# A change to a kernel

A Trainium2 kernel in raw Bass. Each change is traced through the code before it is run; then its result is given, and at the end why.

## The inputs

From the reference program:

~~~python
kernel_name = 'mk_decoder_preln_d4_seqx_r8_9bbc5f'
~~~

The reference program's inputs, by name, type and shape:

~~~text
x: float32 [8, 128, 128]
ctx_2048: float32 [8, 120, 256]
mask_BxS2_if0: int32 [8, 120]
mask_BxS2_ik0: int32 [8, 120]
L0_attn_W_Q: float32 [128, 128]
L0_attn_W_K: float32 [128, 128]
L0_attn_W_V: float32 [128, 128]
L0_attn_W_O: float32 [128, 128]
L0_xattn_W_in: float32 [128, 128]
L0_xattn_b_in: float32 [128]
L0_xattn_g_res: float32 [128]
L0_xattn_g_init: float32 [256]
L0_ffn_gate_w: float32 [128, 8]
L0_ffn_gate_b: float32 [8]
L0_ffn_w1: float32 [8, 128, 512]
L0_ffn_b1: float32 [8, 512]
L0_ffn_w2: float32 [8, 512, 128]
L0_ffn_b2: float32 [8, 128]
L1_attn_ln1_g: float32 [128]
L1_attn_ln1_b: float32 [128]
L1_attn_ln2_g: float32 [128]
L1_attn_ln2_b: float32 [128]
L1_attn_W1: float32 [128, 512]
L1_attn_b1: float32 [512]
L1_attn_W2: float32 [512, 128]
L1_attn_b2: float32 [128]
L1_xattn_b: float32 [1]
L1_ffn_router_w: float32 [8, 128]
L1_ffn_router_b: float32 [8]
L1_ffn_lang_w: float32 [4, 128]
L1_ffn_lang_b: float32 [4]
L1_ffn_w1: float32 [8, 128, 512]
L1_ffn_b1: float32 [8, 512]
L1_ffn_w2: float32 [8, 512, 128]
L1_ffn_b2: float32 [8, 128]
L2_attn_W_in: float32 [128, 512]
L2_attn_conv_w: float32 [4, 256, 256]
L2_attn_conv_b: float32 [256]
L2_attn_W_x: float32 [256, 96]
L2_attn_W_dt: float32 [64, 256]
L2_attn_b_dt: float32 [256]
L2_attn_A_log: float32 [256, 16]
L2_attn_D: float32 [256]
L2_attn_W_out: float32 [256, 128]
L2_xattn_Wq: float32 [128, 1024]
L2_xattn_Wkv: float32 [256, 2048]
L2_xattn_null_kv: float32 [2, 64]
L2_xattn_Wout: float32 [1024, 128]
L2_xattn_ln_scale: float32 [128]
L2_xattn_ln_bias: float32 [128]
L2_ffn_shared_w1: float32 [256, 128]
L2_ffn_shared_w2: float32 [128, 256]
L2_ffn_expert_w1: float32 [8, 256, 128]
L2_ffn_expert_w2: float32 [8, 128, 256]
L2_ffn_router_w: float32 [8, 128]
L2_ffn_ln_gamma: float32 [128]
L2_ffn_ln_beta: float32 [128]
L3_attn_w_qkv: float32 [128, 384]
L3_attn_w_out: float32 [128, 128]
L3_xattn_W_in: float32 [128, 128]
L3_xattn_b_in: float32 [128]
L3_xattn_g_res: float32 [128]
L3_xattn_g_init: float32 [256]
L3_ffn_Wg: float32 [128, 8]
L3_ffn_bg: float32 [8]
L3_ffn_W1: float32 [8, 128, 512]
L3_ffn_b1: float32 [8, 512]
L3_ffn_W2: float32 [8, 512, 128]
L3_ffn_b2: float32 [8, 128]
~~~

## The kernel

This version passes the check below. Parts that the changes do not touch are left out, as marked.

~~~python
from contextlib import ExitStack
import numpy as np
import concourse.bass as bass
from concourse import mybir
F32 = mybir.dt.float32
F32R = mybir.dt.float32r
BF16 = mybir.dt.bfloat16
I32 = mybir.dt.int32
U16 = mybir.dt.uint16
ACT = mybir.ActivationFunctionType
ALU = mybir.AluOpType
AX = mybir.AxisListType
P = 128
B, S, D = 8, 128, 128
TOK = B * S
M, CTX = 120, 256
LN_EPS = 1e-5
HALF = 512
DEPOOL_EPS = 0.001
NEG = -1e30
PT0, OB, MB = 4, 6, 7
Q_SCALE = float(1.0 / np.sqrt(8.0))
def spin(k, pe, bank, n):
    for _ in range(n):
        pe.matmul(k.ps[:, bank, 0:P], k.ident, k.ident, start=True, stop=True)
class Signal:
    def __init__(self, sem):
        self.sem, self.total = sem, 0
    def take(self, count):
        base = self.total
        self.total += count
        return Share(self.sem, base)
class Share:
    def __init__(self, sem, base):
        self.sem, self.base = sem, base
    def upto(self, n):
        return self.sem, n + self.base
class Chain:
    def __init__(self, eng, sem):
        self.eng, self.sem, self.base, self.n = eng, sem, 0, 0
        self.i, self.per = None, 0
    def step(self, ins):
        ins.then_inc(self.sem, 1)
        self.n += 1
# ... lines 45 to 50 left out
    def link(self, ins):
        self.step(ins)
        self.settle()
# ... lines 54 to 65 left out
class Norm:
# ... lines 67 to 79 left out
    def normal(self, dve, h):
        k = self.k
        dve.wait_ge(*self.rstd_ready.upto(h + 1))
        for b in range(4 * h, 4 * h + 4):
            dve.tensor_scalar(k.xn[:, b, :], self.src[:, b, :], k.mv[:, b, 0:1], k.rstd[:, b:b + 1],
                              ALU.subtract, ALU.mult).then_inc(self.xn_ready.sem, 1)
    def vector(self, dve, meanwhile=None):
        for h in range(2):
            self.variance(dve, h)
        if meanwhile is not None:
            meanwhile(dve)
        for h in range(2):
            self.normal(dve, h)
# ... lines 93 to 112 left out
    def tensor_half(self, pe, h, bank=None, n=0):
        k = self.k
        for b in range(4 * h, 4 * h + 4):
            spin(k, pe, bank, n)
            pe.wait_ge(*self.norm.xn_ready.upto(b + 1))
            t = pe.transpose(k.ps[:, self.banks[h], b % 4 * P:(b % 4 + 1) * P], k.xn[:, b, :], k.ident)
        t.then_inc(self.turned.sem, 1)
    def tensor(self, pe):
        for h in range(2):
            self.tensor_half(pe, h)
    def scalar_half(self, act, h):
        k = self.k
        act.wait_ge(*self.turned.upto(h + 1))
        src, dst = k.ps[:, self.banks[h], :], k.xnT[:, h * HALF:(h + 1) * HALF]
        if self.padded is not None:
            src, dst = src.rearrange("p (b t) -> p b t", t=P), self.padded[:, 4 * h:4 * h + 4, 3:3 + P]
        act.activation(dst, src, ACT.Identity, scale=self.scale, bias=self.bias).then_inc(self.xT_ready.sem, 1)
    def scalar(self, act):
        for h in range(2):
            self.scalar_half(act, h)
class Attention:
    STEPS = 2 * B
    def __init__(self, k, norm, turn, kind, setup=None, behind=None):
        self.k, self.norm, self.turn, self.kind = k, norm, turn, kind
# ... lines 137 to 141 left out
        self.T = M if kind == "context" else S
# ... lines 143 to 146 left out
        sig = k.sig
        n = self.STEPS
        self.clear = sig["at_clear"].take(1)
# ... lines 150 to 219 left out
    def project(self, pe):
# ... lines 221 to 223 left out
        for h in range(2):
# ... lines 225 to 228 left out
            pe.wait_ge(*self.turn.xT_ready.upto(h + 1))
# ... lines 230 to 242 left out
    def project_half(self, pe, h):
        k = self.k
        at = slice(h * HALF, (h + 1) * HALF)
        q_bank, k_bank, v_bank = (0, 1, MB) if h else (2, 3, OB)
        pe.wait_ge(*self.turn.xT_ready.upto(h + 1))
        if h:
            pe.wait_ge(*self.p_ready.upto(3))
        for w, bank in zip(k.l3_qk, (q_bank, k_bank)):
            pe.matmul(k.ps[:, bank, :], w, k.xnT[:, at], start=True, stop=True).then_inc(self.qk_done.sem, 1)
# ... lines 252 to 255 left out
    def scores(self, pe, s):
# ... lines 257 to 264 left out
        if s == 4 and self.kind == "packed":
            pe.wait_ge(*self.q_ready.upto(2))
# ... lines 267 to 290 left out
    def times_v(self, pe, s):
# ... lines 292 to 294 left out
        if i == 0:
# ... lines 296 to 302 left out
            else:
                pe.wait_ge(*self.turn.xT_ready.upto(1))
# ... lines 305 to 313 left out
    def back(self, pe, b):
# ... lines 315 to 318 left out
        else:
            pe.wait_ge(*self.turn.xT_ready.upto(2))
# ... lines 321 to 339 left out
    def first_parts(self, dve):
        k = self.k
        if self.kind == "packed":
            self.keys_half(dve, 0)
            dve.wait_ge(*self.q_ready.upto(1))
            dve.wait_ge(*self.turned_qk.upto(2))
        else:
            dve.wait_ge(*self.turn.xT_ready.upto(1))
        self.query_key_parts(dve, k.dchain, 0)
        self.key_blocks(dve, 0)
    def vector(self, dve, after, tail=None):
# ... lines 351 to 437 left out
    def turned_weights(self, dve, s):
# ... lines 439 to 443 left out
        dve.tensor_copy(k.pT[s % 2][0:self.T, :, :].rearrange("t h q -> t (h q)")[:, 0:n],
                        k.ps[0:self.T, PT0:PT0 + 2, :].rearrange("t u n -> t (u n)")[:, 0:n]).then_inc(self.pT_ready.sem, 1)
# ... lines 446 to 465 left out
    def pool(self, pool, after, first, then=None):
        k, c = self.k, self.k.pchain
        if self.kind != "rope":
            pool.wait_ge(*self.turn.xT_ready.upto(1))
# ... lines 470 to 479 left out
        t.then_inc(self.clear.sem, 1)
        c.settle()
        pool.wait_ge(*self.kv_ready.upto(1))
        if self.kind == "packed":
            pool.wait_ge(*self.turned_qk.upto(2))
            pool.wait_ge(*self.q_ready.upto(1))
# ... lines 486 to 490 left out
        pool.wait_ge(*self.clear.upto(1))
# ... lines 492 to 509 left out
        pool.wait_ge(*after.xn_ready.upto(4))
# ... lines 511 to 514 left out
    def query_key_parts(self, eng, c, b):
# ... lines 516 to 518 left out
        if b == 4:
            eng.wait_ge(*self.turn.xT_ready.upto(2))
            if self.kind == "packed":
                eng.wait_ge(*self.turned_qk.upto(4))
                eng.wait_ge(*self.q_ready.upto(2))
# ... lines 524 to 526 left out
    def key_blocks(self, eng, b):
        k, p = self.k, b % 2
        hm = k.head_of4 if self.per == 4 else k.head_of2
        high, low = (k.q_high[p], k.q_low[p]) if self.k_all is self.q_all else (k.k_high[:, 0:self.T], k.k_low[:, 0:self.T])
# ... lines 531 to 551 left out
    def scalar(self, act, tail=None):
        if self.kind == "rope":
            self.setup.scalar_index(act)
            self.turn.scalar_half(act, 1)
            for h in range(2):
                self.values(act, h)
            self.setup.scalar_rows(act)
        for s in range(2):
            self.weights(act, s)
        for s in range(2, self.STEPS + 4):
            if s < self.STEPS:
                self.weights(act, s)
            if s == {"rope": None, "packed": 2}.get(self.kind, 3):
                self.turn.scalar_half(act, 1)
            if s == 3 and self.kind == "packed":
                self.queries(act, 1)
                self.values(act, 1)
            if s % 2:
                if s <= self.STEPS + 1:
                    self.outputs(act, (s - 3) // 2)
                if self.proj and s >= 5:
                    self.outputs_turned(act, (s - 5) // 2)
            if tail is not None and s >= self.STEPS - 1:
                tail(act, s - self.STEPS)
    def values(self, act, h):
        k = self.k
        bank = (OB, MB)[h] if self.kind == "packed" else 2 + h
# ... lines 579 to 581 left out
    def queries(self, act, h):
        k = self.k
        act.wait_ge(*self.qk_done.upto(2 * h + 1))
        act.activation(k.q_all[:, h * HALF:(h + 1) * HALF], k.ps[:, 0 if h else 2, :], ACT.Copy, scale=Q_SCALE)\
            .then_inc(self.q_ready.sem, 1)
# ... lines 587 to 597 left out
    def outputs(self, act, b):
# ... lines 599 to 602 left out
        act.activation(k.o_aug, k.ps[:, OB, 0:2 * P], ACT.Copy).then_inc(self.o_ready.sem, 1)
    def outputs_turned(self, act, b):
# ... lines 605 to 608 left out
        act.activation(k.oT, k.ps[:, MB, 2 * P:3 * P], ACT.Copy).then_inc(self.oT_ready.sem, 1)
class Experts:
    def __init__(self, k, norm, turn, kind):
        self.k, self.norm, self.turn, self.kind = k, norm, turn, kind
# ... lines 613 to 619 left out
        else:
            first = ["shared", 0, 1] if kind == "bit" else [0, 1]
            split = 3 if kind == "bit" else 6
# ... lines 623 to 627 left out
        sig = k.sig
# ... lines 629 to 663 left out
    def bank(self, n, j):
# ... lines 665 to 671 left out
    def sync(self, sp, w1, w2, before=()):
# ... lines 673 to 755 left out
    def route_logits(self, pe, h):
        k = self.k
        R = {"gelu": 12}.get(self.kind, 8)
        bank = 6 + h if self.kind == "bit" else 6
        pe.wait_ge(*self.turn.xT_ready.upto(h + 1))
# ... lines 761 to 795 left out
    def layer2(self, pe, n):
# ... lines 797 to 800 left out
        if self.kind == "dense":
            pe.wait_ge(*self.turn.xT_ready.upto(h + 1))
# ... lines 803 to 843 left out
        at = self.order[n][1] * HALF + j * P
        pe.matmul(k.ps[:, 4 + n % 2, j * P:(j + 1) * P], k.xnT[:, at:at + P], k.ident, start=True, stop=False)
    def scalar(self, act, rates=None, beside=None):
        k = self.k
        for n in range(self.items):
            if n == self.second_at + 1:
                self.turn.scalar_half(act, 1)
                if self.kind == "bit":
                    self.exponentials(act, 0, k.logit[:, 0:4, :])
                if self.kind == "gelu":
                    self.exponentials(act, 0, k.lang)
            if n == 3 and self.kind == "gelu":
                self.exponentials(act, 1, k.logit)
                rates(act)
            self.hidden(act, n)
            if self.crosses(n):
                self.highs(act, n)
            if beside is not None:
                beside(act, n)
            if n == 4 and self.kind == "bit":
                self.exponentials(act, 1, k.logit[:, 4:8, :])
            if n == 2 and self.kind == "gate":
                self.exponentials(act, 0, k.logit)
            if self.b2 and n == 3:
                act.wait_ge(*self.w_turned.upto(1))
                act.activation(k.wT_small, k.ps[0:64, 7, 0:P], ACT.Copy).then_inc(self.wT_ready.sem, 1)
# ... lines 870 to 901 left out
    def split_x(self, dve, h):
        dve.wait_ge(*self.turn.xT_ready.upto(h + 1))
        self.split(dve, self.k.dchain, self.k.xnT, self.x_high, self.x_low, h * HALF).then_inc(self.x_split.sem, 1)
    def vector(self, dve, after=None, done=None, last=None):
# ... lines 906 to 946 left out
    def highs(self, act, n):
# ... lines 948 to 950 left out
        for c in (0, 2):
            act.wait_ge(*self.h_ready.upto(4 * n + c + 2))
            act.activation(k.h_high[n % 2][:, c:c + 2, :], k.hT[n % 2][:, c:c + 2, :], ACT.Copy).then_inc(self.high_ready.sem, 1)
    def lows(self, dve, n):
        k, i = self.k, self.place(n)
        before = [m for m in range(n) if self.crosses(m)]
        for c in (0, 2):
# ... lines 958 to 960 left out
            dve.tensor_tensor(k.h_low[(2 * i + c // 2) % 3], k.hT[n % 2][:, c:c + 2, :],
                              k.h_high[n % 2][:, c:c + 2, :].bitcast(F32), ALU.subtract).then_inc(self.low_ready.sem, 1)
    def split_w2(self, dve, chain, e):
# ... lines 964 to 966 left out
        dve.tensor_tensor(k.w2_low[p], k.w2[p], k.w2_high[p].bitcast(F32), ALU.subtract).then_inc(self.w2_split[p].sem, 1)
    def add_across(self, dve, n):
# ... lines 969 to 978 left out
        if not first:
            ins = dve.tensor_tensor(total, total, k.gated, ALU.add)
# ... lines 981 to 989 left out
    def split(self, eng, chain, v, high, low, at):
# ... lines 991 to 996 left out
    def split_w1(self, eng, chain, e):
        k, p = self.k, e % 2
        eng.wait_ge(*self.w1_loaded[p].upto(16 * (e // 2 + 1)))
        self.split(eng, chain, k.w1[p], k.w1_high[p], k.w1_low[p], 0).then_inc(self.w1_split[p].sem, 1)
    def add(self, dve, n, acc):
# ... lines 1002 to 1006 left out
        if self.kind == "dense":
            ins = dve.tensor_tensor(acc[:, 4 * h:4 * h + 4, :], bcast(k.dense_b2, 1, 4),
                                    k.ps[:, 4 + n % 2, :].rearrange("s (b d) -> s b d", d=D), ALU.add)
        elif e == "shared":
            ins = dve.tensor_tensor(acc[:, 4 * h:4 * h + 4, :], acc[:, 4 * h:4 * h + 4, :],
                                    k.ps[:, 4 + n % 2, :].rearrange("s (b d) -> s b d", d=D), ALU.add)
        else:
            for j in range(4):
# ... lines 1015 to 1018 left out
                ins = dve.scalar_tensor_tensor(acc[:, t, :], k.ps[:, self.bank(n, j), j * P:(j + 1) * P],
# ... lines 1020 to 1024 left out
    def route(self, dve):
# ... lines 1026 to 1041 left out
        if self.kind == "gelu":
# ... lines 1043 to 1045 left out
            dve.tensor_tensor(G4, G4, bcast(k.peak[:, :], 2, 4), ALU.subtract).then_inc(self.l_ready.sem, 1)
# ... lines 1047 to 1100 left out
class Depool:
    def __init__(self, k, norm, turn, w_inT, setup=None):
        self.k, self.norm, self.turn, self.w_inT, self.setup = k, norm, turn, w_inT, setup
# ... lines 1104 to 1115 left out
    def tensor_half(self, pe, h):
        k = self.k
        pe.wait_ge(*self.turn.xT_ready.upto(h + 1))
        for b in range(4 * h, 4 * h + 4):
            m = pe.matmul(k.ps[:, self.banks[h], b % 4 * P:(b % 4 + 1) * P], k.xnT[:, b * P:(b + 1) * P], self.w_inT,
                          start=False, stop=True, skip_group_check=True)
        m.then_inc(self.y_done.sem, 1)
# ... lines 1123 to 1160 left out
class Mamba:
    N, K, C = 16, 4, 2
    def __init__(self, k, norm, turn):
        self.k, self.norm, self.turn = k, norm, turn
        sig = k.sig
# ... lines 1166 to 1199 left out
    def tensor(self, pe, beside):
# ... lines 1201 to 1204 left out
        pe.wait_ge(*self.turn.xT_ready.upto(1))
        self.gate_inputs(pe, 0)
        self.convolve(pe, 0, 0)
        pe.wait_ge(*self.turn.xT_ready.upto(2))
# ... lines 1209 to 1232 left out
        for b in range(B):
            if b % 4 == 0:
                pe.wait_ge(*self.yg_ready.upto(2 + b // 4))
            for c in range(2):
                m = pe.matmul(k.ps[:, b // 4, b % 4 * P:(b % 4 + 1) * P], k.yg[:, c, b * P:(b + 1) * P],
# ... lines 1238 to 1245 stand in the diff
        for c in range(2):
            t = pe.transpose(k.ps[:, PT0 + 1, c * P:(c + 1) * P], k.mb_win[:, c * P:(c + 1) * P], k.ident)
# ... lines 1248 to 1304 left out
        at = self.N + s % self.N
# ... lines 1306 to 1322 left out
    def scalar(self, act):
        k = self.k
        self.gates(act, 0)
        self.convolved(act, 0, 0)
        self.gates(act, 1)
        self.convolved(act, 0, 1)
        self.convolved(act, 1, 0)
        self.narrow_in(act, 0)
        self.convolved(act, 1, 1)
        self.softened(act, 0)
        self.narrow_in(act, 1)
        self.softened(act, 1)
        act.wait_ge(*self.started.upto(1))
        self.decay(act, 0)
        self.spread_in(act, 0)
        act.wait_ge(*self.started.upto(2))
        self.decay(act, 1)
        for s in range(self.steps):
            act.wait_ge(*self.scanned.upto(s + 1))
            c, n = s // self.N, s % self.N
            t = act.activation(k.s_lasts[:, c, n, :], self.last_of(s % 2), ACT.Copy)
            if n == self.N - 1:
                t.then_inc(self.lasts_ready.sem, 1)
            if s + 2 < self.steps:
                self.decay(act, s + 2)
            if s + 1 < self.steps:
                self.spread_in(act, s + 1)
            if s == self.N:
                self.sums_out(act)
    def sums_out(self, act):
# ... lines 1353 to 1355 left out
        act.activation(k.yg[:, 0, :], k.ps[:, 4:6, :].rearrange("p a n -> p (a n)"), ACT.Copy).then_inc(self.y_read.sem, 1)
        act.wait_ge(*self.last_summed.upto(1))
        act.activation(k.s_last[:, 0, :], k.s_last[:, 0, :], ACT.Copy, scale=k.cols[:, j:j + 1]).then_inc(self.y_read.sem, 1)
# ... lines 1359 to 1380 left out
    def narrow_in(self, act, h):
        k = self.k
        at = slice(h * HALF, (h + 1) * HALF)
        act.wait_ge(*self.dl_done.upto(h + 1))
        act.activation(k.dlT[:, at], k.ps[0:64, 4 + h, :], ACT.Copy).then_inc(self.dl_ready.sem, 1)
        act.activation(k.bc[:, at], k.ps[64:128, 4 + h, :], ACT.Copy).then_inc(self.bc_rounded.sem, 1)
# ... lines 1387 to 1390 left out
    def spread_in(self, act, s):
        k = self.k
        act.wait_ge(*self.c_done.upto(s + 1))
        if s >= 2:
            act.wait_ge(*self.sc_ready.upto(s - 1))
# ... lines 1396 to 1406 stand in the diff
        self.driven(dve, 1, 0)
        self.rest_of(dve, 1)
        self.driven(dve, 0, 1)
        dve.wait_ge(*self.gate_ready.upto(4))
        for s in range(self.steps):
            dve.wait_ge(*self.b_done.upto(s + 1))
            dbu = k.ps[:, 6 * (s % 2):6 * (s % 2) + 2, :].rearrange("p a n -> p (a n)")
            dve.tensor_tensor(dbu, dbu, k.du[:, s // self.N, :], ALU.mult).then_inc(self.dbu_done.sem, 1)
            if s == 0:
                self.driven(dve, 1, 1)
            dve.wait_ge(*self.dbu_done.upto(s + 1))
            dve.wait_ge(*self.dA_ready.upto(s + 1))
            if s >= 2:
                dve.wait_ge(*self.sc_ready.upto(s - 1))
            dve.tensor_tensor_scan(k.s[s % 2], k.dA[s % 2].rearrange("p b t -> p (b t)"), dbu,
                                   0.0, ALU.mult, ALU.add).then_inc(self.scanned.sem, 1)
            if s == self.N:
                dve.wait_ge(*self.lasts_ready.upto(1))
                self.last_sum(dve, 0).then_inc(self.last_summed.sem, 1)
        self.gated(dve)
        for h in range(2):
            dve.wait_ge(*self.out_done.upto(h + 1))
            c_.link(dve.tensor_tensor(k.x[:, 4 * h:4 * h + 4, :], k.x[:, 4 * h:4 * h + 4, :],
                                      k.ps[:, h, :].rearrange("s (b d) -> s b d", d=D), ALU.add))
            token_stats(k, dve, k.x, range(4 * h, 4 * h + 4))
            after.variance(dve, h)
    def rest_of(self, dve, h):
        k = self.k
        at = slice(h * HALF, (h + 1) * HALF)
# ... lines 1436 to 1439 left out
        k, at = self.k, slice(h * HALF, (h + 1) * HALF)
# ... lines 1441 to 1488 left out
class WideCross:
    H, DH, T = 16, 64, M + 1
    STEPS = 2 * B
    SHARED = 7
    KEYS0, VALUES0 = (2, 3), (OB, PT0 + 1)
    def __init__(self, k, norm, turn):
        self.k, self.norm, self.turn = k, norm, turn
# ... lines 1496 to 1501 stand in the diff
        self.q_ready = sig["wc_q_ready"].take(n)
        self.k_ready = sig["wc_k_ready"].take(n)
# ... lines 1504 to 1515 left out
    def sync(self, sp, null_v):
        k = self.k
        sp.wait_ge(*self.turn.xT_ready.upto(2))
        sp.dma_start(k.wv[M:M + 1, :].rearrange("o (h d) -> o h d", h=self.H), bcast(null_v, 1, self.H))\
            .then_inc(k.loads["null_v"], 16)
    def pool(self, pool, norm, after):
# ... lines 1522 to 1528 stand in the diff
            w = k.pair[s % 2][:, :, 0:self.T]
            pool.tensor_tensor(w, w, bcast(k.rec[s % 2][:, 0:8], 2, self.T), ALU.mult).then_inc(self.pn_ready.sem, 1)
            if s == 12:
                norm.power(pool, 0)
            if s == 13:
# ... lines 1534 to 1545 stand in the diff
                self.project_values(pe, 1, self.VALUES0[1])
            if s == 0:
                pe.wait_ge(*self.v_ready.upto(2))
            if s >= 3 and s % 2:
                self.out(pe, (s - 3) // 2)
            if 0 <= s < self.STEPS:
                self.turn_weights(pe, s, 0)
            if s + 3 < self.STEPS:
# ... lines 1554 to 1580 stand in the diff
        if b == B // 2:
            pe.wait_ge(*self.turn.xT_ready.upto(2))
        if s >= 6 and s % 2 == 0:
            pe.wait_ge(*self.y_ready.upto(b - 2))
# ... lines 1585 to 1591 stand in the diff
            c = 4 * v + j
# ... lines 1593 to 1625 stand in the diff
        k = self.k
        if r == 0:
            pe.wait_ge(*self.pn_ready.upto(s + 1))
            if s:
                pe.wait_ge(*self.pT_ready.upto(s))
        for j in range(4 * r, 4 * r + 4):
            t = pe.transpose(k.ps[0:self.T, PT0 + r, j % 4 * P:(j % 4 + 1) * P], k.pair[s % 2][:, j, 0:self.T], k.ident)
# ... lines 1633 to 1657 left out
    def vector(self, dve, norm, after):
        k = self.k
        self.queries_in(dve, 0)
        for s in range(-2, self.STEPS + 2):
            if s + 2 < self.STEPS:
                self.maxima(dve, s + 2)
            if s >= 3 and s % 2:
                self.collect(dve, (s - 3) // 2)
            if s + 3 < self.STEPS:
                self.queries_in(dve, s + 3)
            if 0 <= s < self.STEPS:
                self.turned(dve, s)
            if s + 2 < self.STEPS:
                self.sums(dve, s + 2)
            if s >= 4 and s % 2 == 0:
                b = (s - 4) // 2
                dve.wait_ge(*self.y_ready.upto(b + 1))
                token_stats(k, dve, k.r, (b,))
            if s == 10:
                norm.variance(dve, 0)
                norm.centre(dve, 0)
            if s == 11:
                norm.add(dve, 0, after)
            if s == 12:
                after.normal(dve, 0)
# ... lines 1683 to 1688 stand in the diff
        dve.wait_ge(*self.q_done.upto(s + 1))
        dve.tensor_scalar(k.qT[:, 4 * v:4 * v + 4, :].rearrange("p c t -> p (c t)"), k.ps[:, self.SHARED, :], 0.125, None,
                          ALU.mult).then_inc(self.q_ready.sem, 1)
# ... lines 1692 to 1703 left out
    def turned(self, dve, s):
# ... lines 1705 to 1708 left out
        dve.tensor_copy(k.wpT[s % 2][0:self.T, :, :].rearrange("t h q -> t (h q)"),
                        k.ps[0:self.T, PT0:PT0 + 2, :].rearrange("t u n -> t (u n)")).then_inc(self.pT_ready.sem, 1)
    def collect(self, dve, b):
        k = self.k
# ... lines 1713 to 1738 stand in the diff
        act.wait_ge(*self.v_done.upto(s + 1))
        act.activation(k.wv[0:M, v * HALF:(v + 1) * HALF], k.ps[0:M, bank, :], ACT.Copy).then_inc(self.v_ready.sem, 1)
# ... lines 1741 to 1785 left out
class Setup:
    def __init__(self, k):
# ... lines 1788 to 1806 left out
        self.ctxT_ready = k.sig["other_xnT_ready"].take(4)
        self.ms_ready = k.sig["su_ms_ready_or_ff_folded"].take(1)
        self.ctxn_ready = k.sig["other_xn_ready"].take(1)
        self.spread_done = t("spread_done", 2)
# ... lines 1811 to 1817 stand in the diff
        k.arrived(pe, "first")
        spin(k, pe, 5, 7)
        k.arrived(pe, "l0")
# ... lines 1821 to 1828 left out
    def scalar_first(self, act):
        k = self.k
        for j in range(2):
# ... lines 1832 to 1836 left out
            act.activation(k.wT[:, 4 * j + a:4 * j + n, :].rearrange("p j e -> p (j e)"), k.ps[:, 6 + j, a * P:n * P],
                           ACT.Copy).then_inc(self.w_ready.sem, 1)
    def scalar_index(self, act):
        k = self.k
        act.wait_ge(*self.idx_turned.upto(1))
        act.activation(k.idxT[0:M, :], k.ps[0:M, 7, 0:B], ACT.Copy).then_inc(self.idxT_ready.sem, 1)
    def vector_first(self, dve):
        k, c = self.k, self.k.dchain
        dve.wait_ge(*self.w_ready.upto(1))
        for j in range(2):
# ... lines 1847 to 1850 left out
            c.step(t) if j == 0 else t.then_inc(self.flipped.sem, 1)
# ... lines 1852 to 1871 left out
    def tensor_rows(self, pe):
        k = self.k
        k.arrived(pe, "rows")
        pe.transpose(k.ps[:, 6, 0:NROWS], k.rows[0:NROWS, :], k.ident[0:NROWS, 0:NROWS]).then_inc(self.small_turned.sem, 1)
        k.arrived(pe, "routers")
        pe.transpose(k.ps[:, 6, P:P + 20], k.router_rows[0:20, :], k.ident[0:20, 0:20]).then_inc(self.small_turned.sem, 1)
    def scalar_rows(self, act):
        k = self.k
        act.wait_ge(*self.small_turned.upto(2))
        act.activation(k.cols[:, :], k.ps[:, 6, 0:NROWS], ACT.Copy).then_inc(self.small_ready.sem, 1)
        act.activation(k.routerT[:, :], k.ps[:, 6, P:P + 20], ACT.Copy).then_inc(self.small_ready.sem, 1)
# ... lines 1883 to 1917 left out
    def pool_counts(self, pool):
# ... lines 1919 to 1922 left out
        pool.tensor_tensor(k.ctx_n[0:M, :, :], k.ctx[0:M, :].rearrange("p (b c) -> p b c", c=CTX)[:, :, 0:D],
                           bcast(k.ctx_ms[0:M, :], 2, D), ALU.mult).then_inc(self.ctxn_ready.sem, 1)
# ... lines 1925 to 1986 left out
    def vector_scaled(self, dve, h):
# ... lines 1988 to 1991 left out
        dve.tensor_tensor(k.r[:, q, :], k.pooled_raw[:, q, :], bcast(k.wide["g_init0"], 1, 4), ALU.mult)\
            .then_inc(self.raw_used.sem, 1)
    def vector_pooled(self, dve, h):
        k, q = self.k, slice(4 * h, 4 * h + 4)
        dve.wait_ge(*self.raw_used.upto(h + 1))
        k.dchain.link(dve.tensor_tensor(k.x[:, q, :], k.x[:, q, :], k.r[:, q, :], ALU.add))
    def pool_pooled(self, pool):
        k = self.k
        pool.wait_ge(*self.raw_used.upto(2))
# ... lines 2001 to 2023 left out
class BitWeights:
# ... lines 2025 to 2028 left out
        self.rounded = t("rounded", 1)
        self.turned = t("turned", 9)
        self.in_sbuf = t("in_sbuf", 9)
    def vector(self, dve):
        k, c = self.k, self.k.dchain
        k.arrived(dve, "bit")
        for j, (raw, n, width) in enumerate(((k.bit_raw1, 18, P), (k.bit_raw2, 9, 2 * P))):
            sc = k.bit_scale[:, 18 * j:18 * j + n]
            c.link(dve.tensor_reduce(sc, raw[:, :, :], AX.X, ALU.add, apply_absolute_value=True))
            c.link(dve.tensor_scalar(sc, sc, 1.0 / width, 1e-5, ALU.mult, ALU.max))
        c.step(dve.tensor_scalar(k.bit_half[:, :], k.bit_scale[:, :], 0.5, None, ALU.mult))
        dve.tensor_scalar(k.bit_mhalf[:, :], k.bit_scale[:, :], -0.5, None, ALU.mult).then_inc(self.scale_ready.sem, 1)
    def pool(self, pool):
        k, c = self.k, self.k.pchain
        pool.wait_ge(*self.scale_ready.upto(1))
        for j, (raw, n, width) in enumerate(((k.bit_raw1, 18, P), (k.bit_raw2, 9, 2 * P))):
            for t in range(n):
# ... lines 2046 to 2050 left out
                if j == 1 and t == n - 1:
                    last.then_inc(self.rounded.sem, 1)
                else:
                    c.link(last)
    def tensor(self, pe):
        k = self.k
        pe.wait_ge(*self.rounded.upto(1))
        for e in range(9):
            if e >= 2:
                pe.wait_ge(*self.in_sbuf.upto(e - 1))
            for c in range(2):
                pe.transpose(k.ps[:, e % 2, c * P:(c + 1) * P], k.bit_raw1[:, 2 * e + c, :], k.ident)
            for c in range(2):
                t = pe.transpose(k.ps[:, e % 2, (2 + c) * P:(3 + c) * P], k.bit_raw2[:, e, c * P:(c + 1) * P], k.ident)
            t.then_inc(self.turned.sem, 1)
    def scalar(self, act):
        k = self.k
        for e in range(9):
            act.wait_ge(*self.turned.upto(e + 1))
            act.activation(k.bit_w1T[:, e * 256:(e + 1) * 256], k.ps[:, e % 2, 0:256], ACT.Copy)
            act.activation(k.bit_w2T[:, e * 256:(e + 1) * 256], k.ps[:, e % 2, 256:512], ACT.Copy)\
                .then_inc(self.in_sbuf.sem, 1)
class Arena:
    def __init__(self, tensor):
        self.tensor, self.at, self.most = tensor, 0, 0
    def take(self, *shape, dtype=F32):
        n = int(np.prod(shape))
        words = n if dtype == F32 else (n + 1) // 2
        v = self.tensor[:, self.at:self.at + words]
        if dtype == BF16:
            v = v.bitcast(BF16)
        self.at += (words + 7) // 8 * 8
        self.most = max(self.most, self.at)
        assert self.at <= self.tensor.shape[1], (self.at, self.tensor.shape)
        if len(shape) == 2:
            v = v.rearrange("p (a b) -> p a b", a=shape[0])
        elif len(shape) == 3:
            v = v.rearrange("p (a b c) -> p a b c", a=shape[0], b=shape[1])
        return v
    def rewind(self, at):
        self.at = at
class Kit:
    def arrived(self, eng, group):
        eng.wait_ge(self.loads[group], 16 * LOADS[group])
# ... lines 2095 to 2102 left out
mb_scanned mb_sc_ready mb_y_done mb_lasts_ready mb_last_summed mb_y_read mb_yg_ready mb_out_done
wc_s_done wc_max_ready wc_p_ready wc_rec_ready wc_pn_ready wc_pt_done wc_pT_ready wc_y_done wc_y_ready
# ... lines 2105 to 2115 stand in the diff
    with ctx:
        k = Kit()
        k.sig = {n: Signal(ctx.enter_context(nc.semaphore(n))) for n in SIGNALS}
        k.loads = {n: ctx.enter_context(nc.semaphore("ld_" + n)) for n in LOADS}
        k.w1_loaded = [Signal(ctx.enter_context(nc.semaphore(f"w1_loaded{p}"))) for p in range(2)]
        k.w2_loaded = [Signal(ctx.enter_context(nc.semaphore(f"w2_loaded{p}"))) for p in range(2)]
# ... lines 2122 to 2125 left out
        preset = ctx.enter_context(nc.semaphore("preset"))
        stored = ctx.enter_context(nc.semaphore("stored"))
        chains = [ctx.enter_context(nc.semaphore(n)) for n in ("vector_chain", "scalar_chain", "pool_chain")]
        k.pooled_ready = k.sig["su_pooled_ready"].take(1)
# ... lines 2130 to 2135 stand in the diff
        k.ident, k.cosT, k.sinT = (early[:, j * P:(j + 1) * P] for j in range(3))
        k.head_of4, k.head_of2 = early[:, 3 * P:3 * P + 4], early[:, 3 * P + 4:3 * P + 6]
        lower = keep.take(64)
        k.lower = lower.rearrange("p (a b) -> p a b", a=8)
        halves = keep.take(3 * P, dtype=BF16)
        k.ident16, k.causal, k.band = (halves[:, j * P:(j + 1) * P] for j in range(3))
        k.x, k.xn, k.r = (keep.take(B, D) for _ in range(3))
# ... lines 2143 to 2153 left out
        k.wide = {n: wide[:, j, :] for j, n in enumerate(WIDE)}
        k.ln1_g, k.ln1_b, k.dense_b2 = k.wide["ln1_g"], k.wide["ln1_b"], k.wide["dense_b2"]
        bias = keep.take(36)
        k.router_b = {"relu": bias[:, 0:8], "gelu": bias[:, 8:16], "gate": bias[:, 16:24], "bit": bias[:, 28:36]}
        k.lang_b = bias[:, 24:28]
        k.wT = keep.take(6, P)
# ... lines 2160 to 2168 stand in the diff
        k.mb_win, k.mb_conv, k.mb_wx, k.wx_all = keep.take(4 * P), keep.take(8, 2 * P), keep.take(2, 96), keep.take(2, P)
        k.mb_wdt, k.mb_wout = keep.take(2 * P)[0:64, :], keep.take(2, D)
        k.a_log, k.a_exp, k.a_neg, k.s_last = keep.take(2, 16), keep.take(2, 16), keep.take(32), keep.take(2, B)
        k.w, k.logit, k.lang, k.lp = keep.take(64), keep.take(B, 8), keep.take(B, 4), keep.take(B, 5)
        k.peak = keep.take(B)
# ... lines 2174 to 2190 stand in the diff
        k.kb_high, k.kb_low = ([rounded.take(4, P) for _ in range(2)] for _ in range(2))
        k.k_high, k.k_low = (rounded.take(P) for _ in range(2))
        k.w1_high, k.w1_low = ([parts[:, (2 * j + p) * HALF:(2 * j + p + 1) * HALF] for p in range(2)] for j in range(2))
        k.x_parts, k.bit_x_parts = ([v[:, j * TOK:(j + 1) * TOK] for j in range(2)] for v in (k.bit_w1T, parts))
        k.p = [work.take(16, P) for _ in range(2)]
        k.pT4 = [work.take(4, P) for _ in range(2)]
# ... lines 2197 to 2199 left out
        at = work.at
# ... lines 2201 to 2208 left out
        k.rows, k.router_rows = k.pT4[1][:, 0, :], k.pT4[1][:, 1, :]
# ... lines 2210 to 2231 left out
        assert work_rounded.at <= after_attention, (work_rounded.at, after_attention)
        k.gated = k.xnT[:, 0:HALF]
        k.sum_wide = k.r[:, :, :].rearrange("p b d -> p (b d)")
        work.rewind(at)
# ... lines 2236 to 2248 stand in the diff
        k.yg = k.du
        k.s, k.sC = [s2[:, c, :] for c in range(2)], [k_sC[:, c, :] for c in range(2)]
        k.dlT = s2[0:64, 0, :]
        k.cb = [k.xnT, k.r[:, :, :].rearrange("p b d -> p (b d)")]
        k.mb_taps = k.mb_conv.rearrange("p n o -> p (n o)")[:, 0:4 * 2 * P].rearrange("p (n o) -> p n o", n=4)
# ... lines 2254 to 2283 left out
        l2_mamba = Mamba(k, n8, t8)
        n9 = Norm(k)
        t9 = Turn(k, n9)
        l2_cross = WideCross(k, n9, t9)
# ... lines 2288 to 2442 left out
        def _(pe):
# ... lines 2444 to 2458 left out
            l1_dense.tensor(pe, beside=lambda pe, n: pe.wait_ge(*l2_mamba.winT_ready.upto(1)) if n < 0 else None)
            pe.wait_ge(*setup.keyrow.upto(1))
            t6.tensor_half(pe, 0)
            l2_mamba.tensor_taps(pe)
            l1_cross.tensor(pe, tail=lambda pe, j: t7.tensor_half(pe, 0) if j == -1 else None)
            spin(k, pe, 1, 3)
            l1_ffn.tensor(pe, tail=lambda pe: t8.tensor_half(pe, 0))
            bits.tensor(pe)
# ... lines 2467 to 2473 stand in the diff
            l2_ffn.tensor(pe, beside=packed_first)
            l3_attn.tensor(pe, tail=depool_first)
            spin(k, pe, 2, 6)
            l3_ffn.tensor(pe, beside=depool_second)
# ... lines 2478 to 2499 left out
        def _(dve):
# ... lines 2501 to 2529 left out
            dense_sums(dve)
            l1_cross.vector(dve, n7, tail=lambda dve, j: l1_ffn.split_x(dve, 0) if j == 0 else None)
# ... lines 2532 to 2538 stand in the diff
            l2_ffn.split_x(dve, 0)
            l2_after.centre(dve, 1)
# ... lines 2541 to 2553 left out
        def _(act):
# ... lines 2555 to 2571 left out
            l2_mamba.scalar_taps(act)
            l1_cross.scalar(act, tail=lambda act, j: t7.scalar_half(act, 0) if j < 0 else None)
            l1_ffn.scalar(act, l2_mamba.scalar_rates)
            t8.scalar_half(act, 0)
            bits.scalar(act)
# ... lines 2577 to 2583 stand in the diff
            l3_attn.scalar(act, tail=depool_copies)
            l3_ffn.scalar(act, beside=lambda act, n: t13.scalar_half(act, 1) if n == 0 else None)
# ... lines 2586 to 2624 left out
~~~

## The check

Each version is built for the chip and then run in the instruction-level simulator with its race detector on. The run must end, and the outputs must be finite and agree with the reference within bounds. A version can fail by a data race, a semaphore race, a deadlock, NaN or inf, wrong values, a read of memory that it has not written, or a refusal by the build. The simulator fills memory that was never written with NaN and refuses most reads of bytes that still belong to an earlier tile. The race detector takes semaphore waits and drains, with what follows from them, as order. Queue order serves between TensorE's matmuls and transposes, except in the row-tile case below; on another engine it does not order a compute instruction's write after an earlier compute instruction's read, whatever the distance. It also counts as data races, when nothing orders them, two engines on one PSUM bank and 32-partition quadrant, reads included; two matmuls from different row tiles of one tiling mode into one bank and quadrant; and two Pool instructions in which different Q7 cores both read or both write the same 16 partitions, the cores being counted from each operand's start partition. A wait on an engine's compute instruction covers its earlier compute instructions. Most reads of SBUF or PSUM bytes last written under another tensor's name are refused, padding included.

## Change 1, to the kernel above

~~~diff
--- before.py
+++ after.py
@@ -1238,8 +1238,8 @@
                               k.mb_wout[:, c, :], start=c == 0, stop=c == 1)
             if b % 4 == 3:
                 m.then_inc(self.out_done.sem, 1)
-        beside.first_keys(pe, 0)
-        beside.first_keys(pe, 1)
+        for c in range(3):
+            beside.first_keys(pe, c)
     def tensor_win(self, pe):
         k = self.k
         k.arrived(pe, "mamba")
@@ -1396,11 +1396,12 @@
         act.activation(k.cb[s % 2], k.ps[:, 2:4, :].rearrange("p a n -> p (a n)"), ACT.Copy).then_inc(self.c_ready.sem, 1)
     def last_of(self, c):
         return self.k.s[c][:, :].rearrange("p (b t) -> p b t", t=S)[:, :, S - 1]
-    def vector(self, dve, after):
+    def vector(self, dve, after, beside):
         k, c_ = self.k, self.k.dchain
         dve.wait_ge(*self.a_exp.upto(1))
         c_.step(dve.tensor_scalar(k.a_neg[:, :], k.a_exp[:, :, :].rearrange("p c n -> p (c n)"), -1.0, None, ALU.mult))
         c_.settle()
+        beside.split_context(dve)
         dve.wait_ge(*self.u_ready.upto(4))
         self.rest_of(dve, 0)
         self.driven(dve, 0, 0)
@@ -1496,6 +1497,7 @@
         sig = k.sig
         n = self.STEPS
         self.clear = sig["wc_clear"].take(1)
+        self.split = sig["su_raw_used_or_wc_split"].take(2)
         self.q_done = sig["wc_q_done"].take(n)
         self.k_done = sig["wc_k_done"].take(n)
         self.v_done = sig["wc_v_done"].take(n)
@@ -1522,7 +1524,9 @@
         k = self.k
         pool.wait_ge(*self.turn.xT_ready.upto(2))
         k.arrived(pool, "null_k")
-        pool.tensor_copy(k.kT[:, :, M], k.null_k[:, 0:1].to_broadcast([P, 8])).then_inc(self.clear.sem, 1)
+        for v, n in zip(k.kT_runs, (7, 6, 3)):
+            t = pool.tensor_copy(v[:, :, M], k.null_k[:, 0:1].to_broadcast([P, 4 * n]))
+        t.then_inc(self.clear.sem, 1)
         norm.pool_bias(pool)
         for s in range(self.STEPS):
             pool.wait_ge(*self.rec_ready.upto(s + 1))
@@ -1534,12 +1538,19 @@
                 after.power(pool, 0)
     def tensor(self, pe):
         k = self.k
+        self.turn.tensor_half(pe, 0)
+        self.first_keys(pe, 3)
+        self.turn.tensor_half(pe, 1)
         pe.wait_ge(*self.turn.xT_ready.upto(1))
-        pe.wait_ge(*self.k_ready.upto(2))
         self.queries(pe, 0)
-        self.project_values(pe, 0, self.VALUES0[0])
+        self.first_keys(pe, 4)
         pe.wait_ge(*self.clear.upto(1))
         for s in range(-2, self.STEPS + 2):
+            if s == -1:
+                self.first_keys(pe, 5)
+                self.project_values(pe, 0, self.VALUES0[0])
+                self.first_keys(pe, 6)
+                self.first_keys(pe, 7)
             if s + 2 < self.STEPS:
                 self.scores(pe, s + 2)
             if s == -1:
@@ -1554,27 +1565,30 @@
                 self.queries(pe, s + 3)
             if 0 <= s < self.STEPS:
                 self.turn_weights(pe, s, 1)
-            if 2 <= s + 3 < self.STEPS:
-                if s == -1:
-                    spin(k, pe, PT0, 4)
+            if -1 <= s < 7:
                 pe.wait_ge(*self.q_ready.upto(s + 4))
-                self.project_keys(pe, s + 3, self.SHARED)
+                self.project_keys(pe, 1, s + 1, self.SHARED)
             if s == 1:
                 k.arrived(pe, "null_v")
             if 1 <= s <= self.STEPS:
                 self.times_v(pe, s - 1)
             if 2 <= s + 1 < self.STEPS:
-                if s + 3 < self.STEPS:
-                    pe.wait_ge(*self.k_ready.upto(s + 4))
+                if s < 7:
+                    pe.wait_ge(*self.k_ready.upto(8 + s + 2))
+                elif s + 3 < self.STEPS:
+                    pe.wait_ge(*self.q_ready.upto(s + 4))
                 elif s % 2:
                     pe.wait_ge(*self.y_ready.upto((s - 1) // 2))
                 else:
                     pe.wait_ge(*self.v_ready.upto(s + 1))
                 self.project_values(pe, s + 1, self.SHARED)
-    def first_keys(self, pe, h):
-        k = self.k
-        k.arrived(pe, "wide_cross")
-        self.project_keys(pe, h, self.KEYS0[h])
+    def first_keys(self, pe, c):
+        if c == 0:
+            self.k.arrived(pe, "wide_cross")
+            pe.wait_ge(*self.split.upto(2))
+        if c >= 2:
+            pe.wait_ge(*self.k_ready.upto(c - 1))
+        self.project_keys(pe, 0, c, self.KEYS0[c % 2])
     def queries(self, pe, s):
         k = self.k
         b, v = s // 2, s % 2
@@ -1585,7 +1599,7 @@
         elif s >= 5:
             pe.wait_ge(*self.v_ready.upto(s - 2))
         elif s >= 3:
-            pe.wait_ge(*self.k_ready.upto(s))
+            pe.wait_ge(*self.k_ready.upto(8 + s - 2))
         elif s:
             pe.wait_ge(*self.q_ready.upto(s))
         for j in range(4):
@@ -1593,33 +1607,33 @@
             m = pe.matmul(k.ps[:, self.SHARED, j * P:(j + 1) * P], k.wq[:, c * P:(c + 1) * P], k.xnT[:, b * P:(b + 1) * P],
                           start=True, stop=True)
         m.then_inc(self.q_done.sem, 1)
-    def project_keys(self, pe, s, bank):
-        k = self.k
-        b, v = s // 2, s % 2
-        for j in range(4):
-            c = 4 * v + j
-            for e in range(2):
-                m = pe.matmul(k.ps[:, bank, j * P:j * P + M], k.wkv[:, e, c * P:(c + 1) * P],
-                              k.ctxT[:, e, b * M:(b + 1) * M], start=e == 0, stop=e == 1)
+    def project_keys(self, pe, g, c, bank):
+        k = self.k
+        w, x = slice(c * P, (c + 1) * P), slice(4 * g * M, 4 * (g + 1) * M)
+        for e in range(2):
+            for j, (high, ctx) in enumerate(((k.wide_k_high, k.ctxT_high), (k.wkv_low, k.ctxT_high), (k.wide_k_high, k.ctxT_low))):
+                m = pe.matmul(k.ps[:, bank, 0:4 * M], high[:, e, w], ctx[:, e, x], start=e == j == 0, stop=e == 1 and j == 2)
         m.then_inc(self.k_done.sem, 1)
     def project_values(self, pe, s, bank):
         k = self.k
         b, v = s // 2, s % 2
+        x, w, low = slice(b * M, (b + 1) * M), slice(v * HALF, (v + 1) * HALF), slice(TOK + v * HALF, TOK + (v + 1) * HALF)
         for e in range(2):
-            m = pe.matmul(k.ps[0:M, bank, :], k.ctxT[:, e, b * M:(b + 1) * M],
-                          k.wkv[:, e, 1024 + v * HALF:1024 + (v + 1) * HALF], start=e == 0, stop=e == 1)
+            for j, (ctx, wv) in enumerate(((k.ctxT_high, k.wide_v_high[:, e, w]), (k.ctxT_high, k.wkv_low[:, e, low]),
+                                           (k.ctxT_low, k.wide_v_high[:, e, w]))):
+                m = pe.matmul(k.ps[0:M, bank, :], ctx[:, e, x], wv, start=e == j == 0, stop=e == 1 and j == 2)
         m.then_inc(self.v_done.sem, 1)
     def scores(self, pe, s):
         k = self.k
         v = s % 2
         pe.wait_ge(*self.q_ready.upto(s + 1))
-        pe.wait_ge(*self.k_ready.upto(s + 1))
+        pe.wait_ge(*self.k_ready.upto(8 * (s // 8) + 4 * v + 4))
         if s >= 2:
             pe.wait_ge(*self.p_ready.upto(s - 1))
         for j in range(4):
             for r in range(2):
                 rows, c = slice(64 * r, 64 * r + 64), 4 * v + j
-                m = pe.matmul(k.ps[:, 2 * v + r, j * P:j * P + self.T], k.qT[rows, c, :], k.kT[rows, c, :],
+                m = pe.matmul(k.ps[:, 2 * v + r, j * P:j * P + self.T], k.qT[rows, c, :], k.kT[8 * (s // 8) + c][rows, s // 2 % 4, :],
                               start=True, stop=True)
         m.then_inc(self.s_done.sem, 1)
     def turn_weights(self, pe, s, r):
@@ -1683,6 +1697,14 @@
         dve.wait_ge(*self.y_ready.upto(B))
         token_stats(k, dve, k.r, (B - 1,))
         norm.variance(dve, 1)
+    def split_context(self, dve):
+        k, c = self.k, self.k.dchain
+        c.link(dve.tensor_copy(k.ctxT_high, k.ctxT))
+        c.step(dve.tensor_tensor(k.ctxT_low, k.ctxT, k.ctxT_high.bitcast(F32), ALU.subtract))
+        k.arrived(dve, "wide_cross")
+        for high, w in ((k.wide_k_high, slice(0, TOK)), (k.wide_v_high, slice(TOK, 2 * TOK))):
+            c.link(dve.tensor_copy(high, k.wkv[:, :, w]))
+            dve.tensor_tensor(k.wkv_low[:, :, w], k.wkv[:, :, w], high.bitcast(F32), ALU.subtract).then_inc(self.split.sem, 1)
     def queries_in(self, dve, s):
         k = self.k
         v = s % 2
@@ -1713,26 +1735,33 @@
         dve.wait_ge(*self.y_done.upto(b + 1))
         dve.tensor_copy(k.r[:, b, :], k.ps[:, self.SHARED, 0:P]).then_inc(self.y_ready.sem, 1)
     def scalar_first(self, act):
-        for h in range(2):
-            self.keys_in(act, h, self.KEYS0[h])
+        for c in range(3):
+            self.keys_in(act, 0, c, self.KEYS0[c % 2])
+        self.turn.scalar_half(act, 0)
+        self.keys_in(act, 0, 3, self.KEYS0[1])
+        self.turn.scalar_half(act, 1)
+        self.keys_in(act, 0, 4, self.KEYS0[0])
     def scalar(self, act):
         for s in range(-2, self.STEPS + 2):
-            if s < 0:
-                self.values_in(act, s + 2, self.VALUES0[s + 2])
+            if s == -1:
+                self.keys_in(act, 0, 5, self.KEYS0[1])
+                self.values_in(act, 0, self.VALUES0[0])
+                self.keys_in(act, 0, 6, self.KEYS0[0])
+                self.keys_in(act, 0, 7, self.KEYS0[1])
+                self.values_in(act, 1, self.VALUES0[1])
             if s + 2 < self.STEPS:
                 self.weights(act, s + 2)
-            if 2 <= s + 3 < self.STEPS:
-                self.keys_in(act, s + 3, self.SHARED)
+            if -1 <= s < 7:
+                self.keys_in(act, 1, s + 1, self.SHARED)
             if 1 <= s <= self.STEPS:
                 self.outputs(act, s - 1)
             if 2 <= s + 1 < self.STEPS:
                 self.values_in(act, s + 1, self.SHARED)
-    def keys_in(self, act, s, bank):
-        k = self.k
-        v = s % 2
-        act.wait_ge(*self.k_done.upto(s + 1))
-        act.activation(k.kT[:, 4 * v:4 * v + 4, 0:M], k.ps[:, bank, :].rearrange("p (c t) -> p c t", t=P)[:, :, 0:M],
-                       ACT.Copy).then_inc(self.k_ready.sem, 1)
+    def keys_in(self, act, g, c, bank):
+        k = self.k
+        act.wait_ge(*self.k_done.upto(8 * g + c + 1))
+        act.activation(k.kT[8 * g + c][:, :, 0:M], k.ps[:, bank, 0:4 * M].rearrange("p (b t) -> p b t", t=M), ACT.Copy)\
+            .then_inc(self.k_ready.sem, 1)
     def values_in(self, act, s, bank):
         k = self.k
         v = s % 2
@@ -1811,7 +1840,7 @@
         self.patches_ready = t("patches_ready", 2)
         self.pooled_done = t("pooled_done", 2)
         self.raw_ready = t("raw_ready", 2)
-        self.raw_used = t("raw_used", 2)
+        self.raw_used = k.sig["su_raw_used_or_wc_split"].take(2)
         self.keyrow = t("keyrow", 1)
     def tensor_first(self, pe):
         k = self.k
@@ -2105,11 +2134,12 @@
 wc_q_done wc_k_done wc_k_ready wc_av_done wc_o_ready wc_v_done wc_q_ready wc_v_ready su_w_turned
 su_w_ready_or_gate_in0 su_flipped_or_gate_in2 su_small_turned su_small_ready_or_gate_in1 su_idx_ready_or_ff_high_ready su_idx_turned_or_gate_in3 su_idxT_ready su_edges_ready_or_ff_low_ready
 su_count_done_or_gates_stored su_edge_ready su_plug_done su_plug_ready_or_ff_w2_split1 su_pick_ready_or_ff_w2_split0 su_pick_turned_or_ff_sum_turned su_pickT_ready other_x_turned
-other_xnT_ready su_ms_ready_or_ff_folded other_xn_ready su_spread_done su_patches_ready su_raw_ready su_raw_used su_pooled_done
+other_xnT_ready su_ms_ready_or_ff_folded other_xn_ready su_spread_done su_patches_ready su_raw_ready su_raw_used_or_wc_split su_pooled_done
 su_keyrow su_pooled_ready bw_scale_ready bw_rounded bw_turned bw_in_sbuf""".split()
 ROUNDED_WORDS = 9 * 256 + 4 * 512 + 32 + 2048
 WORK_WORDS = 14848
-KEEP_WORDS = 53200 - WORK_WORDS - ROUNDED_WORDS
+SHARED_WORDS = 3 * 1024 + 2048 + 2 * 960 + 6144
+KEEP_WORDS = 53200 - WORK_WORDS - ROUNDED_WORDS - SHARED_WORDS
 PRESETS = 8
 def decoder(nc, a, out):
     ctx = ExitStack()
@@ -2130,6 +2160,9 @@
         keep = Arena(ctx.enter_context(nc.sbuf_tensor("keep", [P, KEEP_WORDS], F32)))
         with nc.sbuf_tensor("work", [P, WORK_WORDS], F32) as plain:
             work = Arena(plain)
+        with nc.sbuf_tensor("shared", [P, SHARED_WORDS], F32) as plain:
+            shared = Arena(plain)
+        shared_rounded = Arena(ctx.enter_context(nc.sbuf_tensor("shared_rounded", [P, SHARED_WORDS], F32R)))
         work_rounded = Arena(ctx.enter_context(nc.sbuf_tensor("work_rounded", [P, WORK_WORDS], F32R)))
         k.ps = ctx.enter_context(nc.psum_tensor("banks", [P, 8, HALF], F32))
         early = keep.take(3 * P + 6)
@@ -2160,9 +2193,14 @@
         k.l0_wvT, k.l0_woT = k.wT[:, 2, :], k.wT[:, 3, :]
         l3_qkv, k.l3_wo = keep.take(3 * D), keep.take(D)
         k.l3_qk, k.l3_wv = [l3_qkv[:, 0:D], l3_qkv[:, D:2 * D]], l3_qkv[:, 2 * D:3 * D]
-        blocks = keep.take(3, TOK)
+        blocks = shared.take(3, TOK)
+        k.wide_v_high = shared_rounded.take(2, TOK)
+        shared_rounded.take(TOK)
         k.b2_blocks = {n: blocks[0:64, j, :] for j, n in enumerate(("relu", "gelu", "gate"))}
-        k.ctx, k.ctxT = keep.take(B * CTX), keep.take(2, B * M)
+        k.ctx, k.ctxT = shared.take(B * CTX), shared.take(2, B * M)
+        k.ctxT_high = shared_rounded.take(2, B * M)
+        shared_rounded.take(B * CTX - 2 * B * M)
+        k.ctxT_low = shared_rounded.take(2, B * M)
         k.pooled_raw = keep.take(B, D)
         k.key_row, k.key_b, k.null_k = keep.take(B * M), keep.take(1), keep.take(1)
         k.bit_w2T = keep.take(9 * 256)
@@ -2174,17 +2212,22 @@
         k.w1 = [keep.take(HALF) for _ in range(2)]
         k.w2 = [keep.take(4, D) for _ in range(2)]
         k.bit_scale, k.bit_half, k.bit_mhalf = (keep.take(27) for _ in range(3))
-        at = keep.at
-        k.bit_raw1, k.bit_raw2 = keep.take(18, P), keep.take(9, 2 * P)
-        keep.rewind(at)
-        k.wq, k.wkv, k.wout = keep.take(8 * P), keep.take(2, 2048), keep.take(8, D)
-        keep.rewind(at + 18 * P + 9 * 2 * P)
-        beyond = keep.take(2, HALF)
+        at = shared.at
+        assert at == shared_rounded.at
+        k.bit_raw1, k.bit_raw2 = shared.take(18, P), shared.take(9, 2 * P)
+        beyond = shared.take(2, HALF)
+        shared.rewind(at)
+        k.wq, k.wkv, k.wout = shared.take(8 * P), shared.take(2, 2048), shared.take(8, D)
+        shared_rounded.take(8 * P)
+        k.wkv_low = shared_rounded.take(2, 2048)
         k.gate_wide = [beyond[:, 0, :], beyond[:, 1, :], blocks[:, 0, 0:HALF], blocks[:, 0, HALF:TOK]]
         rounded = Arena(ctx.enter_context(nc.sbuf_tensor("rounded", [P, ROUNDED_WORDS], F32R)))
         k.bit_w1T, parts = rounded.take(9 * 256), rounded.take(4 * HALF)
         k.fold = rounded.take(32)
+        at = rounded.at
         k.w2_high, k.w2_low = ([rounded.take(4, D) for _ in range(2)] for _ in range(2))
+        rounded.rewind(at)
+        k.wide_k_high = rounded.take(2, TOK)
         k.bc, k.bc_low = parts[64:128, 0:TOK], parts[96:128, 0:TOK]
         rounded.rewind(0)
         k.q_high, k.q_low = ([rounded.take(P) for _ in range(2)] for _ in range(2))
@@ -2236,13 +2279,21 @@
         k.qT, k.woT = work.take(8, P), work.take(8, P)
         k.wpT = [work.take(8, P) for _ in range(2)]
         work.rewind(0)
+        work.take(2, TOK)
+        runs_at = work.at
+        work.rewind(0)
         k.gate, k.u = work.take(2, TOK), work.take(2, TOK)
         k.delta, k.du, k_sC = work.take(2, TOK), work.take(2, TOK), work.take(2, TOK)
         at = work.at
         work.take(2, TOK)
         s2 = work.take(2, TOK)
         work.rewind(at)
-        k.kT, k.wv = work.take(8, M + 1), work.take(16 * 64)
+        k.wv = work.take(16 * 64)
+        runs = [work.take(7, 4 * (M + 1))]
+        work.rewind(runs_at)
+        runs += [work.take(6, 4 * (M + 1)), k.mb_conv.rearrange("p n o -> p (n o)")[:, 0:3 * 4 * (M + 1)].rearrange("p (n t) -> p n t", n=3)]
+        k.kT_runs = [v.rearrange("p n (b t) -> p (n b) t", b=4) for v in runs]
+        k.kT = [v[:, j, :].rearrange("p (b t) -> p b t", b=4) for v, n in zip(runs, (7, 6, 3)) for j in range(n)]
         work.rewind(at)
         k.xpad = work.take(8, 131)
         k.dA = [k.u[:, c, :].rearrange("p (b t) -> p b t", t=S) for c in range(2)]
@@ -2467,7 +2518,6 @@
             t8.tensor_half(pe, 1)
             pe.wait_ge(*bits.in_sbuf.upto(9))
             l2_mamba.tensor(pe, l2_cross)
-            t9.tensor(pe)
             l2_cross.tensor(pe)
             t11.tensor_half(pe, 0)
             spin(k, pe, 0, 4)
@@ -2532,7 +2582,7 @@
             l1_ffn.vector_start(dve, split_first=False)
             l1_ffn.vector(dve, n8)
             n8.normal(dve, 1)
-            l2_mamba.vector(dve, n9)
+            l2_mamba.vector(dve, n9, l2_cross)
             for h in range(2):
                 n9.normal(dve, h)
             l2_cross.vector(dve, l2_after, n11)
@@ -2577,7 +2627,6 @@
             t8.scalar_half(act, 1)
             l2_mamba.scalar(act)
             l2_cross.scalar_first(act)
-            t9.scalar(act)
             l2_cross.scalar(act)
             t11.scalar_half(act, 0)
             l2_ffn.scalar(act, beside=packed_copies)
~~~

### Trace

1. The hunks in order.
   - `Mamba.tensor`: three `first_keys` calls instead of two (banks 2, 3).
   - `Mamba.vector`: calls `beside.split_context`.
   - `WideCross.__init__`: two counts of `su_raw_used_or_wc_split`.
   - `pool`: column M is filled over three `kT_runs`, then `clear`.
   - `tensor`, `first_keys`, `queries`: the order is rebuilt around eight keys of group 0, eight of group 1, and 16 values.
   - `project_keys`, `project_values`: three fp32r products per half.
   - `scores`: reads `kT[8 * (s // 8) + c]`.
   - `split_context`: writes `ctxT_high/low`, `wide_k_high`, `wide_v_high`, `wkv_low`.
   - `scalar_first`, `scalar`, `keys_in`: follow the new order.
   - `Setup`: `raw_used` is renamed.
   - Constants: `SHARED_WORDS` is added and `KEEP_WORDS` shrinks.
   - Allocations: `shared` and `shared_rounded` are opened between `work` and `work_rounded`.
   - Views: blocks, ctx, ctxT, bit_raw, wq/wkv/wout move to `shared`; `wide_k_high` and the kT runs are laid out anew.
   - Callers: the `t9.tensor` and `t9.scalar` calls move inside.

2. Key counts. PE order for group 0 is c = 0, 1, 2, then 3, 4, 5, 6, 7 on banks 2, 3, 2, 3, and so on. `first_keys(c)` waits `k_ready.upto(c - 1)` for c >= 2, so c = 2 needs one evacuation and c = 3 needs two. ScalarE makes these in `scalar_first` in the same order: keys 0, 1, 2, turn half 0, key 3, turn half 1, key 4. PE issues half 0 before key 3 and half 1 before key 4, so no cycle appears here.

3. Does the stretch at s = -1 cycle? PE at s = -2 issues `scores(0)`, which needs `k_ready.upto(4)`, and has already queued key 4. ScalarE at s = -2 runs `weights(0)`, and at s = -1 `keys_in` 5, value 0, keys 6 and 7, value 1. PE at s = -1 issues key 5, value 0, keys 6 and 7, then `scores(1)`, which needs `k_ready.upto(8)`, then value 1. `weights(1)` comes after value 1 on ScalarE, and value 1 on PE does not need it. This closes for the printed lines.

4. Group 1. At s = -1, PE waits `q_ready.upto(3)` and makes key 8 on SHARED; at s = 6 it makes key 15. `scores(8)`, issued at s = 6, needs `8 + 0 + 4` = 12; keys 8 to 14 have been issued by s = 5. `scores(9)`, issued at s = 7, needs 16, and key 15 was issued at s = 6. `project_values(s + 1)` at s = 1 waits `upto(11)`, the evacuation of key 10 from SHARED. `queries(3)` waits `upto(9)`, which is key 8. The counts hold.

5. kT layout. `gate` and `u` take 4096 words, then `delta`, `du` and `k_sC` bring `at` to 10240. `wv` is 10240-11264, and 7 x 484 = 3388 more ends at 14652, under 14848. The second run is 2048-4952. The third is 1452 of the 2048 words of `mb_conv`. Is `s2` (12288-14336) dead when key 2 lands there? ScalarE waits `k_done`, whose matmuls follow the output projection's `yg_ready` waits on PE, and those follow the scans. The Pool fills follow `xT_ready.upto(2)`. Whether `pair` misses 2048-4952 stands in left-out lines.

6. Splits and widths. `project_keys` writes 4 x 120 = 480 columns, within one 512-word bank. In the shared arenas, blocks are 0-3072, ctx 3072-5120 and ctxT 5120-7040. In the rounded one, `wide_v_high` is 0-2048, `ctxT_high` 3072-4992 and `ctxT_low` 5120-7040, exactly over ctxT. `wkv_low` is 8064-12160, exactly over `wkv`. The low parts are formed element for element in place after the high copy is linked. `wide_k_high` starts at 2304 + 2048 + 32 = 4384 in `rounded` and ends at 6432, its whole size.

7. Space. The constants sum to 53200 words, 212800 bytes, against about 208 KiB = 212992 usable. The kept totals fit only if each plain tensor shares bytes with its rounded twin, so leaving a `with` must free its bytes.

8. Do the twins still coincide? The lines run in this order:
   - `with nc.sbuf_tensor("work", [P, WORK_WORDS], F32) as plain:`, freed at once;
   - `with nc.sbuf_tensor("shared", [P, SHARED_WORDS], F32) as plain:`, freed at once;
   - `shared_rounded`, held;
   - `work_rounded`, held.

   KEEP_WORDS is 53200 - 14848 - 6432 - 13184 = 18736. With space reused after a free, `work` takes 18736-33584. It is freed, so `shared` takes 18736-31920. That is freed too, and `shared_rounded` takes 18736-31920 and stays. `work_rounded` then starts at 31920, not 18736. In the earlier code nothing stood between `work` and `work_rounded`, so they met.

9. The consequence is that `work` and `shared` are one set of bytes for 13184 words. Could their lifetimes be disjoint? `k.ctx` is `shared` 3072-5120. `k.p` takes work words 0-4096 and `k.pT4` 4096-5120. `k.rows` is `k.pT4[1][:, 0, :]`, work words 4608-4736, and the router rows are 4736-4864. Both lie inside ctx: 4608 - 3072 = 1536 = 6 x 256, the start of batch 6's row of `ctx`. `tensor_rows` waits for load group "rows", so `rows` is filled by a load, and ctx is an input read in `pool_counts`. The loader lines are left out, but nothing in the names gives these two tensors any reason to be ordered.

10. Other meetings are as direct. `blocks`, `shared` 0-3072, hold the b2 rows of later expert layers, over `k.p` at 0-4096, where attention layers write. `bit_raw1/2`, `shared` 7040-11648, must live until `bits.pool` and `bits.tensor`, over work used by l0 and l1 layers and by Mamba's `du`, `k_sC` and `xpad`. Mamba's `gate`, `u`, `delta` and `du` lie over `wide_v_high`, `ctxT_high`, `ctxT_low` and `wkv`, all live during Mamba. `split_context` reads and writes them on VectorE with no wait on ScalarE's `gates`, which write `k.gate` over `wide_v_high`.

11. What is met first? DMAs are ordered only by completion semaphores, by the Trainium skill's DMA page. The weight loads were placed for private bytes, so a load landing in `shared` and a load or engine write in `work` meet with nothing between them. An unordered overwrite comes before the read that would be refused for a foreign name. Where some wait happens to order the writes, the likely result is a refused read instead, because the bytes were last written under another tensor's name. Wrong numbers likely come behind both.

12. Weighing. The overlap in step 8 is certain if a freed region is reused at the same place, which the old `work`/`work_rounded` pair and the space total both require. The queue counts and the splits hold in the printed lines. The forecast is a data race between accesses to `work` and to `shared`, with a refused read of foreign bytes as the nearest alternative.

Verdict before the run: it fails with a data race (chance of passing: 4 in 100).

### Result

The version failed with a data race.

~~~text
RaceCondition: Single-core race (core 0)
WRITE(work) without proper synchronization with prior op WRITE(shared) which is Pool instruction #12, but this WRITE is only synchronized with Pool instructions through #4. The current op is SDMA packets on HWDGE queue of SP (qSPDynamicHW) engines 0,1,2,3,4,5,6,7,8,9,10,11,12,13,14,15 (#3 on engine 0).
Prior Instruction I-10785 :  PL Memset out=[dt.float32@shared_set:[[13184, 64], [1, 3072]]] mode=Const constant=0  update:S[preset]++1
Current Instruction I-55 :  SP DMACopy out=[dt.float32@work_set+1024:[[14848, 128], [1, 128]]] in=[dt.float32@in_L0_attn_W_Q_dram_set:[[128, 128], [1, 128]]] queue=qSPDynamicHW mode=Copy oob_is_err=True cce_op=AluOpType.bypass single_packet=False ant_dge_precooked=True  update:S[ld_l0]+=16
~~~

## Trying a fix

Step 8 found it. `I-55` writes `work+1024` and Pool's `I-10785` clears `shared` words 0 to 3072. Both tensors start at word 18736, so these bytes meet. A repair has to open `work_rounded` straight after `work` is freed, before either `shared` tensor.

~~~diff
--- before.py
+++ after.py
@@ -2161,8 +2161,8 @@
         with nc.sbuf_tensor("work", [P, WORK_WORDS], F32) as plain:
             work = Arena(plain)
+        work_rounded = Arena(ctx.enter_context(nc.sbuf_tensor("work_rounded", [P, WORK_WORDS], F32R)))
         with nc.sbuf_tensor("shared", [P, SHARED_WORDS], F32) as plain:
             shared = Arena(plain)
         shared_rounded = Arena(ctx.enter_context(nc.sbuf_tensor("shared_rounded", [P, SHARED_WORDS], F32R)))
-        work_rounded = Arena(ctx.enter_context(nc.sbuf_tensor("work_rounded", [P, WORK_WORDS], F32R)))
         k.ps = ctx.enter_context(nc.psum_tensor("banks", [P, 8, HALF], F32))
         early = keep.take(3 * P + 6)
~~~

With `work_rounded` held at 18736 to 33584, `shared` and its twin both take 33584 to 46768, and `rounded` ends at 53200. The total does not change, and the two regions no longer meet. The queue counts and twin offsets hold in the printed lines. The remaining risk is a hidden second fault: `pair` over the kT run, the lifetimes of `wide_k_high` over `w2_high`, or the order in which the shared semaphore's counts are taken. Chance of passing: 83 in 100.

The patched version passed the check.

The pass confirms that the reported race went with the overlap, and shows no second fault in the simulator; the patched version was not run on a chip. The patch cures the fault by making the bytes disjoint, adds no wait and gives up no part of the change. The first try's "has to open `work_rounded` straight after `work` is freed, before either `shared` tensor" is too strict: opening the whole `shared` pair before `work` also makes them disjoint. The forecast's risks about `pair` and `w2_high` rested partly on left-out lines.

## Why change 1 failed

The rule, from the check and the message, is that two writes to the same bytes need an order. Before the change no tensor stood between `work` and `work_rounded`, so they met, and the plain tensors now in `shared` had bytes in `keep`, apart from `work`. A chip could be harmed too (not run): the memset can zero weights that have landed. By the Trainium skill's page on DMA, the DMA engines wait on no semaphore: a wait is made by the sequencer that issues the load. By the message this load is ordered after Pool's instructions only through #4, and the memset is #12.

The trace in hindsight. The forecast of a data race was right, and step 8 decided it. Step 9 rested on left-out loader lines, and step 10 on left-out bodies of `gates` and the loads. Step 11 named a load landing in `shared` against a load or engine write in `work`; the reported pair has the kinds the other way round, and the trace did not single it out. The pass of the patched version settles, for the simulator, the open doubt of step 5 about `pair` and the counts of steps 2 to 4. The refused read, named as the alternative, did not appear either: in the patched version `work` and `shared` no longer meet.

To carry over. When a tensor is added to a layout where a plain tensor is opened and freed so that its rounded twin lands on it, add up the addresses in order of opening and freeing. A tensor opened after the plain one is freed and before its twin is opened takes the freed bytes. Check that each twin still lands on its own plain tensor, and that any separate buffers that share bytes have their accesses ordered.
